# A change to a kernel

A Trainium2 kernel in raw Bass. Each change is traced through the code before it is run; then its result is given, and at the end why.

## The inputs

From the reference program:

~~~python
kernel_name = 'mk_seq_preln_d2_jaxref_r8_21b268'
~~~

The reference program's inputs, by name, type and shape:

~~~text
L0_attn_token_embeddings: float32 [8, 512, 128]
L0_attn_splat_positions: float32 [64, 128]
L0_attn_splat_log_scales: float32 [64]
L0_attn_splat_amplitudes: float32 [64]
L0_attn_Wv: float32 [128, 128]
L0_attn_Wo: float32 [128, 128]
L0_ffn_weight: float32 [128, 128]
L0_ffn_ln_gamma: float32 [128]
L0_ffn_ln_beta: float32 [128]
L1_attn_Wqa: float32 [128, 64]
L1_attn_Wqb: float32 [64, 128]
L1_attn_Wkva: float32 [128, 32]
L1_attn_Wkvb: float32 [32, 64]
L1_attn_Wout: float32 [128, 128]
L1_attn_bout: float32 [128]
L1_ffn_w_router: float32 [16, 128]
L1_ffn_gate_up_proj: float32 [16, 128, 512]
L1_ffn_down_proj: float32 [16, 256, 128]
L1_ffn_w_gate: float32 [256, 128]
L1_ffn_w_up: float32 [256, 128]
L1_ffn_w_down: float32 [128, 256]
~~~

## The kernel

This version passes the check below. Parts that the changes do not touch are left out, as marked.

~~~python
from contextlib import ExitStack
import numpy as np
import concourse.bass as bass
from concourse import mybir
F32, BF16 = mybir.dt.float32, mybir.dt.bfloat16
I32, U32 = mybir.dt.int32, mybir.dt.uint32
ALU = mybir.AluOpType
ACT = mybir.ActivationFunctionType
AX = mybir.AxisListType.X
REDUCE_ADD, REDUCE_MAX = bass.bass_isa.ReduceOp.add, bass.bass_isa.ReduceOp.max
P = 128
B, T = 8, 512
TILES = T // P
NSPLAT = 64
H, KVH, HD = 16, 4, 8
GRP = H // KVH
QC, KC = H * HD, KVH * HD
RC = QC + KC
NE, FE = 16, 256
LN_EPS, FFN_LN_EPS, EPS_BETA, EPS_SPLAT = 1e-5, 1e-3, 1e-5, 1e-8
QB = 128.0
MASKED = -1e30
CAP = B * T + P
ROW = 2 * P + 1
NOBODY = B * T
SLOTS = B * T // P + NE - 1
# ... lines 27 to 47 stand in the diff
    "UP0": [("UP0", 0)], "UP1": [("UP1", 0)], "GATE0": [("GATE0", 0)], "GATE1": [("GATE1", 0)],
    "ROUTER": [("ROUTER", 0), ("EXPERT_IN", 2)]}
ACT_STEPS = {n: [(n, 0)] for n in ("T2", "SPLITA", "SPLITB", "CT", "OT", "T3", "GATE0", "GATE1")} | {
    "Y": [("NORM2", 5)], "OUTP": [("NORM3", 6)], "ROUTER": [("ROUTER", 1), ("EXPERT_IN", 3)],
# ... lines 52 to 58 left out
    for kv in range(KVH):
# ... lines 60 to 69 left out
    for (kv, u), pieces in order.items():
# ... lines 71 to 89 left out
def bank_uses(name, b, kv=None):
    if isinstance(b, int) and (name, b) in HEAD:
# ... lines 92 to 96 left out
    off = {0: 1, None: None}.get(kv, 0) if name == "CT" else next(o for v in PLAN.values() for p, o in v if p == name)
    body = b - off
# ... lines 99 to 108 stand in the diff
        nonlocal at
        n = int(np.prod(shape[1:]))
        view = region[0:shape[0], at:at + n]
        at += n
        assert at <= region.shape[1], (at, region.shape)
        if len(shape) == 3:
            view = view.rearrange("p (a b) -> p a b", a=shape[1])
        elif len(shape) == 4:
            view = view.rearrange("p (a b c) -> p a b c", a=shape[1], b=shape[2])
        return view
    return tile
def build(nc, ins, out):
    ctx = ExitStack()
    with ctx:
        def sb(name, shape, dt=F32):
            return ctx.enter_context(nc.sbuf_tensor(name, shape, dt))
        def sem(name):
            return ctx.enter_context(nc.semaphore(name))
        x_d = ins["x"].rearrange("b (j p) f -> b p j f", p=P)
        out_rows = out.rearrange("b t f -> (b t) f")
# ... lines 129 to 135 stand in the diff
        down = zt[:, 0:B].rearrange("p b t -> p (b t)").rearrange("p (e c f) -> p e c f", e=NE, c=FE // P)
        stage = sb("stage", [P, W_RING * T])
        splat_tile, mixer_tile, expert_tile = carve(stage), carve(stage), carve(stage)
        turned = sb("turned", [P, 2800])
# ... lines 140 to 150 stand in the diff
            "wkva": [P, 32], "wkvb": [32, 2 * KC], "router": [NE, P],
            "wg": [P, 2, P], "wu": [P, 2, P], "wd": [P, FE]}.items()} | {
# ... lines 153 to 186 left out
        xn2, xt2 = sb("xn2", [P, TILES, P]), sb("xt2", [P, T])
        rot_c, rot_s = sb("rot_c", [P, 2, RC]), sb("rot_s", [P, 2, RC])
        rot, rest = sb("rot", [P, 2, RC]), sb("rest", [P, 2, RC])
# ... lines 190 to 201 stand in the diff
        a_et = [a_xt[i][0:NSPLAT] for i in lanes]
# ... lines 203 to 210 stand in the diff
        rden = sb("rden", [P, TILES, GRP])
        o_tok = [output_tile([P, TILES, P]) for i in two]
        o_t = output_tile([P, T])
# ... lines 214 to 222 left out
        rows = [sb(f"rows{i}", [P, TILES, ROW]) for i in two]
# ... lines 224 to 237 left out
        bank = [ctx.enter_context(nc.psum_tensor(f"bank{i}", [P, T], F32)) for i in range(8)]
        MAXB, SCB, AVB, PREB, POSTB = bank[0:2], bank[2:5], bank[5], bank[6], bank[7]
        names = """w_p w_small w_ffn w_attn w_moe w_rope w_experts
            const_pool const_dve ident_ready s_dve s_act s_pe1 s_copy1 s_pe2 s_copy2 beta_part beta_sum wq_ready
            x_loaded0 x_loaded1 x_loaded2 x_loaded3
# ... lines 243 to 252 stand in the diff
            d_out_ready scatter_turn out_sent0 out_sent1 out_sent2 out_sent3 out_sent4 out_sent5 out_sent6 out_sent7""".split()
# ... lines 254 to 256 left out
        def _(sp):
            load = lambda dst, src, sm: sp.dma_start(dst, src).then_inc(s[sm], 16)
# ... lines 259 to 276 left out
            for q in lanes:
                sp.wait_ge(s[f"x_loaded{q}"], 16)
                load(xres[:, LANES + q], x_d[LANES + q], f"x_loaded{q}")
            load(rope_c[:], ins["rope_c"], "w_rope")
            load(rope_s[:], ins["rope_s"], "w_rope")
# ... lines 282 to 323 stand in the diff
                body(i * 2 + 2, 0, i + 1)
            body(B - 1, 1, B // 2 - 1, nxt=False)
            sp.wait_ge(s["x2"], 8 * B)
            sp.dma_start(down[:], ins["down"].rearrange("e (c p) f -> p e c f", p=P)).then_inc(s["w_experts"], 16)
            sp.wait_ge(s["table"], 1)
            for e in range(NE):
                end = sp.value_load(base_i[0:1, e:e + 1], min_val=0, max_val=NE * CAP)
                sp.dma_start(rows_d[bass.ds(end, P), :], pad_rows[:]).then_inc(s["pads_sent"], 16)
            for i in two:
                sp.wait_ge(s[f"rows_sent{i}"], 16 * TILES * B // 2)
            sp.wait_ge(s["pads_sent"], 16 * (NE + 1))
            sp.wait_ge(s["table_ready"], 1)
            def load_slot(n, r, past, waits=True):
                at = sp.value_load(s_row[0:1, bass.ds(n, 1)], min_val=0, max_val=NE * CAP)
# ... lines 338 to 347 left out
            for r in range(OUT_R):
                sp.wait_ge(s[f"out_sent{r}"], 16 * len(range(r, SLOTS, OUT_R)))
        @block.gpsimd
        def _(pool):
            g = nc.gpsimd
            g.memset(ident[:], 0.0).then_inc(s["const_pool"], 1)
            g.memset(identb[:], 0.0).then_inc(s["const_pool"], 1)
# ... lines 355 to 369 stand in the diff
            g.iota(s_val[:, 0:1].bitcast(I32), pattern=[[0, 1]], base=0, channel_multiplier=1).then_inc(s["const_pool"], 1)
            g.memset(pad_rows[:], 0.0).then_inc(s["const_pool"], 1)
# ... lines 372 to 380 stand in the diff
                for q in lanes:
                    b = i * LANES + q
                    pool.wait_ge(s["a_arg"], b + 1)
                    root(f_rs[q][:, 1], f_rs[q][:, 0], "a_rstd")
            roots(0)
            for i in range(ROUNDS):
                if i + 1 < ROUNDS:
                    roots(i + 1)
                for q in lanes:
                    b = i * LANES + q
                    pool.wait_ge(s["a_arg2"], 2 * b + 2)
                    root(a_rs[q][:, 1], a_rs[q][:, 0], "a_rstd2")
                    pool.wait_ge(s["a_rstd2"], 2 * b + 1)
# ... lines 394 to 401 stand in the diff
                pool.wait_ge(s["rstd2"], 2 * b + 1)
                g.tensor_tensor(rs2[:, 3], rs2[:, 2], rs2[:, 1], ALU.mult).then_inc(s["rstd2"], 1)
            def xbias(b):
                pool.wait_ge(s["xn2_ready"], 4 * b + 4)
                xb = xres[:, b] if isinstance(b, int) else xres[:, bass.ds(b, 1)].rearrange("p a j f -> p (a j) f")
                g.tensor_tensor(xb, xb, bout_rows[:].unsqueeze(1).to_broadcast([P, TILES, P]), ALU.add)\
                 .then_inc(s["xbias"], 1)
            def add(b, hf):
                if not isinstance(b, int) or 2 * b + hf:
                    pool.wait_ge(s["rest_lo"], 2 * b + hf)
                pool.wait_ge(s["rope_mul"], 6 * b + 3 * hf + 3)
                g.tensor_tensor(rot[:], rot_c[:], rot_s[:], ALU.add).then_inc(s["rope_add"], 1)
# ... lines 414 to 417 left out
                g.tensor_tensor(rest[:], rot[:], parts[:, 2 * hf:2 * hf + 2, :, 0], ALU.subtract).then_inc(s["rest_lo"], 1)
# ... lines 419 to 422 left out
            def outp(b, par):
                pool.wait_ge(s["arg3"], 2 * b + 2)
                root(rs3[:, 1], rs3[:, 0], "rstd3")
                pool.wait_ge(s["rstd3"], 2 * b + 1)
                g.tensor_tensor(rs3[:, 3], rs3[:, 2], rs3[:, 1], ALU.mult).then_inc(s["rstd3"], 1)
            def down_scatter(b, par, j):
                if j == 0:
                    pool.wait_ge(s["post_free"], bank_uses("DOWN", b))
# ... lines 431 to 433 left out
                    g.tensor_tensor(idle_pool[:, 0:1], idle_pool[:, 1:2], idle_pool[:, 1:2], ALU.add)
# ... lines 435 to 440 stand in the diff
                for hf in two:
                    add(b, hf)
                    part_rest(b, hf)
                    part_low(b, hf)
            def body(b, par, prev=True, nxt=True):
                steps = steps_of(plan(prev, nxt)[0], POOL_STEPS)
                for kv in range(KVH):
                    for u in range(UNITS):
                        for step, name, off, _ in steps.get((kv, u), ()):
# ... lines 450 to 453 left out
                            elif step == "XBIAS":
                                xbias(b + 2)
                            elif step.startswith("SCATTER"):
# ... lines 457 to 462 stand in the diff
                body(i * 2 + 2, 0)
            body(B - 1, 1, nxt=False)
# ... lines 465 to 467 left out
            def scatter(n, r, past):
                pool.wait_ge(s["d_out_ready"], n + 1)
                pool.wait_ge(s["scatter_turn"], n)
                g.tensor_tensor(idle_pool[:, 2:3], idle_pool[:, 1:2], idle_pool[:, 1:2], ALU.add).then_inc(s["scatter_turn"], 1)
# ... lines 472 to 479 left out
        def _(act):
# ... lines 481 to 553 left out
            def split_a(b, n, par, past):
                act.wait_ge(s["pre_full"], n + 1)
                if not isinstance(b, int) or b > 0:
                    act.wait_ge(s[f"parts_stored{1 - par}"], 32 * (past + par))
                a.copy(qt[:, 0:2], PREB[:].bitcast(BF16).rearrange("p (c t) -> p c t", c=2)).then_inc(s["pre_free"], 1)
            def split_b(b, n):
                act.wait_ge(s["pre_full"], n + 1)
                both = PREB[:].bitcast(BF16)
                a.copy(qt[:, 2], both[:, 0:T])
# ... lines 563 to 569 stand in the diff
                a.copy(o_t[:], POSTB[:]).then_inc(s["post_free"], 1)
# ... lines 571 to 579 left out
            def av_copy(b, kv):
# ... lines 581 to 596 stand in the diff
                    t2(b, n)
                elif name in ("QKV0", "QKV1"):
# ... lines 599 to 605 left out
            def body(b, par, past, prev=True, nxt=True):
                steps = steps_of(plan(prev, nxt)[0], ACT_STEPS)
                before_prev = past + par - 1 if not isinstance(past, int) or prev else 0
                for kv in range(KVH):
                    for u in range(UNITS):
                        for step, name, off, n in steps.get((kv, u), ()):
# ... lines 612 to 633 left out
                            elif step == "T3":
                                t3(b - 1, post)
                            elif step == "ROUTER":
# ... lines 637 to 643 stand in the diff
            with act.Fori(0, B // 2 - 1) as i:
                body(i * 2 + 1, 1, i)
                body(i * 2 + 2, 0, i + 1)
            body(B - 1, 1, B // 2 - 1, nxt=False)
# ... lines 648 to 688 left out
        def _(dve):
            v = nc.vector
            v.memset(ones[:], 1.0).then_inc(s["const_dve"], 1)
            v.memset(onesb[:], 1.0).then_inc(s["const_dve"], 1)
            for i in two:
                v.memset(vv[i][:], 0.0).then_inc(s["const_dve"], 1)
            v.memset(small[:], 0.0).then_inc(s["const_dve"], 1)
            v.memset(idle[:], 0.0).then_inc(s["const_dve"], 1)
            dve.wait_ge(s["const_dve"], 6)
            small_s = lambda c: small[0:NSPLAT, c:c + 1]
# ... lines 699 to 705 stand in the diff
            dve.wait_ge(s["s_dve"], 3)
            v.tensor_reduce(small_s(3), squares[:], AX, ALU.add).then_inc(s["s_dve"], 1)
            v.tensor_scalar(scaled_p[:], w_in["p"][:], small_s(1), -2.0, ALU.mult, ALU.mult).then_inc(s["s_dve"], 1)
            v.tensor_scalar(diag_a[:], ident[0:NSPLAT, 0:NSPLAT], small_s(1), None, ALU.mult).then_inc(s["s_dve"], 1)
# ... lines 710 to 712 left out
            v.tensor_reduce(small[:, 8:9], w_in["wffn"][:], AX, ALU.add, apply_absolute_value=True).then_inc(s["beta_part"], 1)
# ... lines 714 to 734 left out
                    v.tensor_scalar(f_rs[q][:, 0], f_mv[q][:, :, 1], LN_EPS, None, ALU.add).then_inc(s["a_arg"], 1)
            def tables():
# ... lines 737 to 745 left out
                v.tensor_tensor(wq[:], wq_pos[:], wq_neg[:], ALU.subtract).then_inc(s["wq_ready"], 1)
                for k in two:
# ... lines 748 to 761 stand in the diff
            for i in range(ROUNDS):
# ... lines 763 to 804 left out
                    v.tensor_scalar(a_rs[q][:, 2], a_mv[q][:, :, 0], -1.0, None, ALU.mult).then_inc(s["a_arg2"], 1)
# ... lines 806 to 821 left out
                v.tensor_scalar(zc[:], z, zlim[:, 2:3], zlim[:, 3:4], ALU.min, ALU.max).then_inc(s["zclip"], 1)
# ... lines 823 to 835 left out
                v.tensor_scalar(rs2[:, 0], mv2[:, :, 1], LN_EPS, None, ALU.add).then_inc(s["arg2"], 1)
                v.tensor_scalar(rs2[:, 2], mv2[:, :, 0], -1.0, None, ALU.mult).then_inc(s["arg2"], 1)
            def qkv(b, par, n, hf):
# ... lines 839 to 844 left out
                v.tensor_tensor(rot_c[:], o[:, :, 0:RC], rope_c[:, tiles], ALU.mult).then_inc(s["rope_mul"], 1)
                for odd in two:
                    pair = lambda t, w: t.rearrange("p j (n two) -> p j n two", two=2)[:, :, :, w]
                    v.tensor_tensor(pair(rot_s[:], odd), pair(o[:, :, 0:RC], 1 - odd), pair(rope_s[:, tiles], odd), ALU.mult)\
                     .then_inc(s["rope_mul"], 1)
                v.tensor_copy(v_next[:, tiles], o[:, :, RC:RC + KC]).then_inc(s["pre_free"], 1)
            def values(b, par, n):
                dve.wait_ge(s["pre_free"], n)
                if not isinstance(b, int) or b >= 2:
# ... lines 854 to 873 stand in the diff
                o = POSTB[:].rearrange("p (j h c) -> p j h c", j=TILES, h=GRP)
                v.reciprocal(rden[:], o[:, :, :, HD]).then_inc(s["o_rden"], 1)
                dve.wait_ge(s["o_rden"], g + 1)
# ... lines 877 to 879 left out
            def outp(b, n):
                dve.wait_ge(s["post_full"], n + 1)
                dve.wait_ge(s["xbias"], b + 1)
                xb = xres[:, b] if isinstance(b, int) else xres[:, bass.ds(b, 1)].rearrange("p a j f -> p (a j) f")
                v.tensor_tensor(xb, POSTB[:].rearrange("p (j f) -> p j f", j=TILES), xb, ALU.add).then_inc(s["post_free"], 1)
            def stats3(b, half):
# ... lines 886 to 892 left out
                v.tensor_scalar(rs3[:, 0], mv3[:, :, 1], LN_EPS, None, ALU.add).then_inc(s["arg3"], 1)
                v.tensor_scalar(rs3[:, 2], mv3[:, :, 0], -1.0, None, ALU.mult).then_inc(s["arg3"], 1)
# ... lines 895 to 957 left out
            def body(b, par, past, prev=True, nxt=True):
                steps = steps_of(plan(prev, nxt)[0], DVE_STEPS)
                before_prev = past + par - 1 if not isinstance(past, int) or prev else 0
# ... lines 961 to 970 stand in the diff
                                y(b + 2, pre)
                            elif name in ("QKV0", "QKV1"):
# ... lines 973 to 1065 left out
            def d_slot(n, r, past):
                if not isinstance(n, int) or n + 1 < SLOTS:
                    d_step(n + 1, r + 1)
                if not isinstance(n, int) or n > 0:
                    back = (r - 1) % OUT_R
# ... lines 1071 to 1079 left out
            d_output(SLOTS - 1, (SLOTS - 1) % OUT_R, (SLOTS - 1) // OUT_R)
        @block.tensor
# ... lines 1082 to 1088 stand in the diff
            turn = lambda o, i: t.transpose(o, i, ident[0:i.shape[0], 0:i.shape[0]]).then_inc(s["s_pe1"], 1)
            turn(bank[0][:, 0:128], w_in["wv"][:])
# ... lines 1091 to 1108 left out
            def turn_tiles(dst, src, idn=None):
                for j in range(TILES):
                    last = t.transpose(dst[:, P * j:P * j + P], src(j), ident[:])
                return last
            with pe.Fori(0, ROUNDS) as i:
# ... lines 1114 to 1124 left out
                for q in lanes:
# ... lines 1126 to 1128 left out
                    for j in range(1, TILES):
                        last = t.transpose(bank[2 * q][:, NSPLAT * j:NSPLAT * j + NSPLAT], a_et[q][:, P * j:P * j + P],
# ... lines 1131 to 1162 left out
            def y(b, n):
                pre_bank(n)
                pe.wait_ge(s["zclip"], b + 1)
                for j in range(TILES):
                    last = mm(PREB[:, P * j:P * j + P], zc[:, P * j:P * j + P], wq[:])
# ... lines 1168 to 1172 left out
            def qkv(b, n, hf):
                pre_bank(n)
                for j in two:
                    c = P * (2 * hf + j)
                    last = mm(PREB[:, (RC + KC) * j:(RC + KC) * (j + 1)], xt2[:, c:c + P], wqkv[:])
                last.then_inc(s["pre_full"], 1)
            def split_a(b, n):
                pre_bank(n)
                pe.wait_ge(s["part_lo"], 2 * b + 2)
                both = PREB[:].bitcast(BF16)
                for c in two:
                    for j in range(TILES):
                        last = t.transpose(both[:, T * c + P * j:T * c + P * j + P], parts[:, j, 0:QC, c], identb[:])
                last.then_inc(s["pre_full"], 1)
            def split_b(b, n):
                pre_bank(n)
                both = PREB[:].bitcast(BF16)
                for j in range(TILES):
                    t.transpose(both[:, P * j:P * j + P], parts[:, j, 0:QC, 2], identb[:])
                for j in range(TILES):
                    last = t.transpose(both[0:3 * KC, T + P * j:T + P * j + P], parts[:, j, QC:RC].rearrange("p k c -> p (k c)"), identb[:])
                last.then_inc(s["pre_full"], 1)
            def ct(gb, kv, n):
                pre_bank(n)
# ... lines 1197 to 1203 stand in the diff
                pe.wait_ge(s["av_copied"], KVH * b + kv + 1)
# ... lines 1205 to 1208 left out
            def outp(b, n):
                post_bank(n)
                for j in range(TILES):
                    last = mm(POSTB[:, P * j:P * j + P], o_t[:, P * j:P * j + P], w_in["wout"][:])
# ... lines 1213 to 1217 left out
            def router(b, n):
                post_bank(n)
                for j in range(TILES):
                    last = mm(POSTB[:, NE * j:NE * j + NE], xt3[:, P * j:P * j + P], router_t[:])
# ... lines 1222 to 1225 left out
            def rank(b, n):
# ... lines 1227 to 1233 left out
                for k in range(TILES):
                    last = mm(POSTB[:, TILES * NE:(TILES + 1) * NE], onesb[:], onehot[:, k], k == 0, k == TILES - 1)
                last.then_inc(s["post_full"], 1)
            def down_shared(b, n):
                post_bank(n)
                pe.wait_ge(s["pre_free"], bank_uses("UP1", b))
                for j in range(TILES):
# ... lines 1241 to 1291 stand in the diff
                for u in HEAD_MAX.get((name, b), ()):
                    max_unit(0, 0, 0, 0, u)
# ... lines 1294 to 1296 left out
            def body(b, par, past, prev=True, nxt=True):
                order, _ = plan(prev, nxt)
                for kv in range(KVH):
                    for u in range(UNITS):
                        for name, off, n in order.get((kv, u), ()):
# ... lines 1302 to 1328 left out
                            elif name == "RANK":
                                rank(b - 1, post)
# ... lines 1331 to 1342 stand in the diff
                                av(*((b, par, kv - 1) if kv else (b - 1, 1 - par, KVH - 1)), ktile)
            body(0, 0, 0, prev=False)
            with pe.Fori(0, B // 2 - 1) as i:
# ... lines 1346 to 1354 stand in the diff
                if name == "OT":
                    ot(B - 1, 1, n)
                elif name == "OUTP":
# ... lines 1358 to 1387 left out
            def d_turn_inner(n, r):
# ... lines 1389 to 1391 left out
                for c in two:
                    last = t.transpose(bank[4 + r % 2][:, P * c:P * c + P], d_h[r % 2][:, P * c:P * c + P], ident[:])
                last.then_inc(s["d_ht_ps"], 1)
            def d_down(n, r, e):
# ... lines 1396 to 1398 left out
                for c in two:
                    last = mm(bank[6 + r % 2][:, 0:P], d_ht[r % 2][:, P * c:P * c + P],
# ... lines 1401 to 1458 left out
~~~

## The check

Each version is built for the chip and then run in the instruction-level simulator with its race detector on. The run must end, and the outputs must be finite and agree with the reference within bounds. A version can fail by a data race, a semaphore race, a deadlock, NaN or inf, wrong values, a read of memory that it has not written, or a refusal by the build. The simulator fills memory that was never written with NaN and refuses most reads of bytes that still belong to an earlier tile.

## Change 1, to the kernel above

~~~diff
--- before.py
+++ after.py
@@ -27,21 +27,30 @@
 OUT_R = 8
 FULL = (SLOTS - 2) // OUT_R
 LANES, ROUNDS = 4, B // 4
-MAX_UNITS = [(0, 0, 4), (1, 0, 2), (1, 2, 2)] + [(2, h, 1) for h in range(4)] + [(3, h, 1) for h in range(4)]
-SCORE_UNITS = [(0, h, 1) for h in range(4)] + [(1, h, 1) for h in range(4)] + [(2, 0, 2), (2, 2, 2), (3, 0, 4)]
+MAX_UNITS, SCORE_UNITS = [], []
+for pieces in ([(3, 0, 0, 512)], [(3, 1, 0, 512)], [(2, 0, 0, 384), (0, 0, 384, 128)], [(2, 1, 0, 384), (0, 1, 384, 128)],
+               [(1, 0, 0, 256), (1, 1, 256, 256)]):
+    MAX_UNITS += [(0, pieces), (1, pieces)]
+for pieces in ([(0, 0, 0, 512)], [(0, 1, 0, 512)], [(1, 0, 0, 384), (3, 0, 384, 128)], [(1, 1, 0, 384), (3, 1, 384, 128)],
+               [(2, 0, 0, 256), (2, 1, 256, 256)]):
+    SCORE_UNITS += [(1, pieces), (0, pieces)]
 UNITS = len(SCORE_UNITS)
-LAST_OF_TILE = [3, 7, 9, 10]
+HALF = P // 2
+SHIFT_ROW = 48
+SPLITS = ((0, 0), (1, 0), (2, 0), (0, 1), (1, 1), (0, 2))
+AV_ORDER = [0, 1, 3, 2]
+AV_NEEDS = {0: 4, 1: 8, 3: 8, 2: 10}
+AV_AT = {7: [(0, 0)], 1: [(1, 1), (1, 3)], 3: [(1, 2)]}
+AV_COPY_AT, CLIP_AT, VALUES_AT = 4, (1, 5), (0, 9)
+SC_BANKS = 3
 W_RING = UNITS
-AV_AT = {7: (0, 0), 10: (0, 1), 1: (1, 2), 2: (1, 3)}
-AV_COPY_AT, CLIP_AT, VALUES_AT = 3, (1, 5), (0, 9)
-SC_BANKS = 3
 PLAN = {
-    (0, 3): [("CT", 0)], (0, 5): [("SPLITA", 1)], (0, 6): [("AVT", -1)], (0, 8): [("SPLITB", 1), ("OT", -1)],
-    (0, 10): [("OUTP", -1)],
-    (1, 3): [("CT", 0)], (1, 6): [("AVT", 0)], (1, 7): [("Y", 2)], (1, 8): [("T3", -1)], (1, 10): [("ROUTER", -1)],
-    (2, 1): [("GATE0", -1)], (2, 2): [("UP0", -1)], (2, 4): [("CT", 0), ("GATE1", -1)], (2, 6): [("UP1", -1)],
-    (2, 8): [("T2", 2)], (2, 9): [("AVT", 0)], (2, 10): [("QKV0", 2)],
-    (3, 1): [("RANK", -1)], (3, 3): [("QKV1", 2)], (3, 4): [("DOWN", -1)], (3, 5): [("CT", 1)], (3, 7): [("AVT", 0)],
+    (0, 2): [("CT", 0)], (0, 3): [("SPLITA", 1)], (0, 4): [("SPLITB", 1)], (0, 6): [("AVT", -1)], (0, 8): [("OT", -1)],
+    (0, 9): [("OUTP", -1)],
+    (1, 2): [("CT", 0)], (1, 6): [("AVT", 0)], (1, 7): [("Y", 2)], (1, 8): [("T3", -1)], (1, 9): [("ROUTER", -1)],
+    (2, 1): [("GATE0", -1)], (2, 2): [("CT", 0), ("UP0", -1)], (2, 4): [("GATE1", -1)], (2, 5): [("UP1", -1)],
+    (2, 6): [("AVT", 0)], (2, 7): [("T2", 2)], (2, 9): [("QKV0", 2)],
+    (3, 1): [("RANK", -1)], (3, 2): [("CT", 1)], (3, 3): [("QKV1", 2)], (3, 4): [("DOWN", -1)], (3, 6): [("AVT", 0)],
 }
 DVE_STEPS = {n: [(n, 0)] for n in ("QKV0", "QKV1", "AVT", "RANK", "DOWN")} | {
     "Y": [("Y", 0), ("STATS2A", 1), ("STATS2B", 2)], "OUTP": [("OUTP", 0), ("STATS3A", 2), ("STATS3B", 4)],
@@ -99,10 +108,13 @@
     order, _ = plan(not isinstance(body, int) or body > 0, not isinstance(body, int) or body < B - 1)
     n = next(n for (slot, u), v in order.items() for p, o, n in v if p == name and (kv is None or CT_OF[slot] == kv))
     return (pre_use if name in PRE_PIECES else post_use)(body, n) + 1
-def prior(u, ring):
-    if u >= ring:
-        return 0, u - ring
-    return 1, max(v for v in range(UNITS) if v % ring == u)
+def score_bank(par, kv, u):
+    return (UNITS * (KVH * par + kv) + u) % SC_BANKS
+def score_units_back(par, kv, u):
+    at, around = UNITS * (KVH * par + kv) + u, 2 * KVH * UNITS
+    if at >= SC_BANKS:
+        return SC_BANKS
+    return at + around - max(v for v in range(around) if v % SC_BANKS == at % SC_BANKS)
 def carve(region):
     at = 0
     def tile(shape):
@@ -129,7 +141,6 @@
         rows_d = nc.dram_tensor("expert_rows", [NE * CAP + P, ROW], F32, kind="Internal").ap()
         q_d = [nc.dram_tensor(f"q_parts{i}", [3, QC, T], BF16, kind="Internal").ap() for i in range(2)]
         k_d = [nc.dram_tensor(f"k_parts{i}", [KC, 3, T], BF16, kind="Internal").ap() for i in range(2)]
-        c_d = [nc.dram_tensor(f"shift_parts{i}", [2, GRP, T], BF16, kind="Internal").ap() for i in range(2)]
         xres = sb("xres", [P, B + 1, TILES, P])
         zt = sb("zt", [P, B + 1, T])
         gate_up = sb("gate_up", [P, NE, 2 * FE])
@@ -140,11 +151,11 @@
         setup_tile, output_tile = carve(turned), carve(turned)
         two = range(2)
         ident, identb = sb("ident", [P, P]), sb("identb", [P, P], BF16)
-        causal = sb("causal", [P, P], BF16)
+        causal = sb("causal", [P, T])
         before = sb("before", [P, P], BF16)
         onesb, ones = sb("onesb", [P, P], BF16), sb("ones", [P, P])
         half = sb("half", [P, TILES])
-        causal_t = sb("causal_t", [P, P], BF16)
+        junk = sb("junk", [P, 2, T], BF16)
         idle, idle_pool = sb("idle", [P, 3]), sb("idle_pool", [P, 3])
         w_in = {n: setup_tile(s) for n, s in {
             "p": [NSPLAT, P], "wv": [P, P], "wo": [P, P], "wffn": [P, P], "wqa": [P, 64], "wqb": [64, P],
@@ -190,12 +201,12 @@
         parts = sb("parts", [P, TILES, RC, 3], BF16)
         qt = sb("qt", [P, 3, T], BF16)
         kt = sb("kt", [3 * KC, T], BF16)
-        q8 = [sb(f"q8_{i}", [P, H, T], BF16) for i in two]
+        q8 = [sb(f"q8_{i}", [P, H // 2, T], BF16) for i in two]
         k8 = [sb(f"k8_{i}", [P, KVH, T], BF16) for i in two]
         vv = [sb(f"vv{i}", [P, TILES, KVH, 32]) for i in two]
         v_next = sb("v_next", [P, TILES, KC])
-        late_tile = carve(q8[1][:].rearrange("p h t -> p (h t)").bitcast(F32))
-        lane_tile = [splat_tile, splat_tile, late_tile, late_tile]
+        late_tile = [carve(q8[i][:].rearrange("p h t -> p (h t)").bitcast(F32)) for i in two]
+        lane_tile = [splat_tile, splat_tile, *late_tile]
         a_xn = [lane_tile[i]([P, TILES, P]) for i in lanes]
         a_xt = [lane_tile[i]([P, T]) for i in lanes]
         a_sq = [lane_tile[i]([P, T]) for i in lanes]
@@ -203,8 +214,8 @@
         a_e = [lane_tile[i]([P, TILES, NSPLAT]) for i in lanes]
         a_gt = [lane_tile[i]([P, NSPLAT]) for i in lanes]
         a_m = [lane_tile[i]([NSPLAT, P + 1]) for i in lanes]
-        negmax = [sb(f"negmax{i}", [P, TILES, GRP]) for i in two]
-        shift = [sb(f"shift{i}", [P, TILES, 2, GRP], BF16) for i in two]
+        rowmax = [sb(f"rowmax{i}", [P, TILES, 2, 2]) for i in two]
+        shift = [sb(f"shift{i}", [P, TILES, 2, 2, 2], BF16) for i in two]
         shift_t = [sb(f"shift_t{i}", [2 * GRP, T], BF16) for i in two]
         w_ring = [mixer_tile([P, T]) for i in range(W_RING)]
         av_sb = [output_tile([P, T]) for i in two]
@@ -243,10 +254,10 @@
             a_stats a_rstd a_xn a_xt_ps a_xt a_d2_ps a_d2 a_e_ps a_e a_gt_ps a_gt a_et a_m_ps a_m a_o_ps a_den a_x1
             a_stats2 a_rstd2 a_zn a_zt_ps a_zt a_zmax zlim_part zlim_all zlim
             pre_full pre_free post_full post_free
-            zclip x2 arg2 arg3 a_arg a_arg2 q8_clear xbias rstd2 xn2_ready rope_mul v_ready rope_add part_hi rest_lo part_mid part_lo
+            zclip x2 arg2 arg3 a_arg a_arg2 xbias rstd2 xn2_ready rope_mul v_ready rope_add part_hi rest_lo part_mid part_lo
             parts_stored0 parts_stored1 parts_loaded0 parts_loaded1
-            max_ps max_done shift_split shift_stored0 shift_stored1 shift_loaded0 shift_loaded1
-            score_ps exp_done av_ps av_copied o_rden stats3 rstd3 xn3_ready
+            max_ps max_taken max_done shift_split shift_loaded0 shift_loaded1
+            score_ps exp_done mask_taken w_masked av_ps av_copied o_rden stats3 rstd3 xn3_ready
             route score_tanh expert_in tanh_g place_ready numbered
             rows_sent0 rows_sent1 pads_sent pad_ready table table_ps table_ready
             slot_in0 slot_in1 slot_in2 slot_in3 slot_in4 slot_in5 slot_in6 slot_in7 d_xt_ps d_xt_ready d_gu_ps d_tanh d_sg d_hid d_ht_ps d_ht_ready d_dn_ps
@@ -282,42 +293,41 @@
             load(gate_up[:], ins["gate_up"].rearrange("e p f -> p e f"), "w_experts")
             sp.wait_ge(s["pad_ready"], 1)
             sp.dma_start(rows_d[NE * CAP:NE * CAP + P, :], pad_rows[:]).then_inc(s["pads_sent"], 16)
-            sp.wait_ge(s["const_dve"], 12)
-            def parts_round_trip(b, par, past):
+            sp.wait_ge(s["const_pool"], 14)
+            def parts_to_rows(b, par, past):
                 sp.wait_ge(s["pre_free"], bank_uses("SPLITB", b))
                 st, ld = s[f"parts_stored{par}"], s[f"parts_loaded{par}"]
-                sp.wait_ge(ld, 12 * 16 * past)
+                sp.wait_ge(ld, 24 * 16 * past)
                 sp.dma_start(q_d[par].rearrange("c p t -> p c t"), qt[:]).then_inc(st, 16)
                 sp.dma_start(k_d[par].rearrange("c p t -> (c p) t"), kt[:]).then_inc(st, 16)
                 if not isinstance(b, int) or b >= 2:
                     sp.wait_ge(s["score_ps"], KVH * UNITS * (b - 1))
-                if isinstance(b, int) and b == 1:
-                    sp.wait_ge(s["q8_clear"], 1)
                 sp.wait_ge(st, 32 * past + 32)
-                for g, (qp, kp) in enumerate(((0, 0), (1, 0), (2, 0), (0, 1), (1, 1), (0, 2))):
-                    r = slice(HD * g, HD * g + HD)
-                    sp.dma_start(q8[par][r], q_d[par][qp].rearrange("(h d) t -> d h t", d=HD)).then_inc(ld, 16)
-                    sp.dma_start(k8[par][r], k_d[par][:, kp].rearrange("(h d) t -> d h t", d=HD)).then_inc(ld, 16)
-            def shift_round_trip(b, par, kv, groups):
+                for r in two:
+                    q_half = q_d[par].rearrange("c (j r d) t -> r c d j t", r=2, d=HD)[r]
+                    for g, (qp, kp) in enumerate(SPLITS):
+                        at = HALF * r + HD * g
+                        sp.dma_start(q8[par][at:at + HD], q_half[qp]).then_inc(ld, 16)
+                        sp.dma_start(k8[par][at:at + HD], k_d[par][:, kp].rearrange("(h d) t -> d h t", d=HD)).then_inc(ld, 16)
+            def shift_to_rows(b, par, kv, groups):
                 g = kv % 2
                 sp.wait_ge(s["pre_free"], bank_uses("CT", b, kv))
-                st, ld = s[f"shift_stored{g}"], s[f"shift_loaded{g}"]
-                sp.wait_ge(ld, 16 * groups)
-                sp.dma_start(c_d[g].rearrange("c h t -> (c h) t"), shift_t[g][:]).then_inc(st, 16)
-                sp.wait_ge(st, 16 * groups + 16)
+                ld = s[f"shift_loaded{g}"]
                 if kv == 0 and not (isinstance(b, int) and b < 2):
                     sp.wait_ge(s["score_ps"], KVH * UNITS * (b - 1))
-                sp.dma_start(q8[par][64:66, GRP * kv:GRP * kv + GRP, :], c_d[g]).then_inc(ld, 16)
-            parts_round_trip(0, 0, 0)
-            shift_round_trip(0, 0, 0, 0)
+                for r in two:
+                    at = HALF * r + SHIFT_ROW
+                    sp.dma_start(q8[par][at:at + 2, 2 * kv:2 * kv + 2, :], shift_t[g][GRP * r:GRP * r + GRP]).then_inc(ld, 16)
+            parts_to_rows(0, 0, 0)
+            shift_to_rows(0, 0, 0, 0)
             def body(b, par, past, nxt=True):
-                shift_round_trip(b, par, 1, 2 * b)
+                shift_to_rows(b, par, 1, 2 * b)
                 if nxt:
-                    parts_round_trip(b + 1, 1 - par, past + par)
-                shift_round_trip(b, par, 2, 2 * b + 1)
-                shift_round_trip(b, par, 3, 2 * b + 1)
+                    parts_to_rows(b + 1, 1 - par, past + par)
+                shift_to_rows(b, par, 2, 2 * b + 1)
+                shift_to_rows(b, par, 3, 2 * b + 1)
                 if nxt:
-                    shift_round_trip(b + 1, 1 - par, 0, 2 * b + 2)
+                    shift_to_rows(b + 1, 1 - par, 0, 2 * b + 2)
             body(0, 0, 0)
             with sp.Fori(0, B // 2 - 1) as i:
                 body(i * 2 + 1, 1, i)
@@ -355,15 +365,12 @@
             g.memset(causal[:], 0.0).then_inc(s["const_pool"], 1)
             g.memset(before[:], 0.0).then_inc(s["const_pool"], 1)
             g.memset(half[:], -0.5).then_inc(s["const_pool"], 1)
-            g.memset(causal_t[:], 0.0).then_inc(s["const_pool"], 1)
             g.memset(idle_pool[:], 0.0).then_inc(s["const_pool"], 1)
-            pool.wait_ge(s["const_pool"], 7)
-            for m, op, fill, cm, step in ((ident, ALU.not_equal, 1.0, 1, -1), (identb, ALU.not_equal, 1.0, 1, -1),
-                                          (causal, ALU.is_ge, MASKED, 1, -1), (before, ALU.is_ge, 1.0, 1, -1)):
-                g.affine_select(out=m[:], in_=m[:], compare_op=op, fill=fill, base=0, pattern=[[step, P]],
+            pool.wait_ge(s["const_pool"], 6)
+            for m, op, fill, cm, step in ((ident[:], ALU.not_equal, 1.0, 1, -1), (identb[:], ALU.not_equal, 1.0, 1, -1),
+                                          (causal[:, T - P:T], ALU.is_ge, MASKED, 1, -1), (before[:], ALU.is_ge, 1.0, 1, -1)):
+                g.affine_select(out=m, in_=m, compare_op=op, fill=fill, base=0, pattern=[[step, P]],
                                 channel_multiplier=cm).then_inc(s["ident_ready"], 1)
-            g.affine_select(out=causal_t[:], in_=causal_t[:], compare_op=ALU.is_ge, fill=MASKED, base=0, pattern=[[1, P]],
-                            channel_multiplier=-1).then_inc(s["ident_ready"], 1)
             g.iota(token_no[:], pattern=[[T, B], [P, TILES]], base=0, channel_multiplier=1).then_inc(s["const_pool"], 1)
             g.iota(s_tmp[:].bitcast(I32), pattern=[[CAP, NE]], base=0, channel_multiplier=0).then_inc(s["const_pool"], 1)
             g.iota(ended[:].bitcast(I32), pattern=[[-1, NE]], base=NE, channel_multiplier=0).then_inc(s["const_pool"], 1)
@@ -372,9 +379,9 @@
             g.iota(s_val[:, 1:2].bitcast(I32), pattern=[[0, 1]], base=NOBODY, channel_multiplier=0).then_inc(s["const_pool"], 1)
             pool.wait_ge(s["beta_part"], 1)
             g.partition_all_reduce(small[:, 9:10], small[:, 8:9], P, REDUCE_ADD).then_inc(s["beta_sum"], 1)
-            clear = lambda tile: g.memset(tile[:].bitcast(F32) if tile.dtype != F32 else tile[:], 0.0)
-            for tile in (k8[0], k8[1], q8[0]):
-                clear(tile).then_inc(s["const_pool"], 1)
+            for tile in k8:
+                g.memset(tile[:], -1.0).then_inc(s["const_pool"], 1)
+            unseen = g.to_reg(0.0)
             def root(dst, src, sm):
                 g.tensor_tensor(dst, src, half[:], ALU.pow).then_inc(s[sm], 1)
             def roots(i):
@@ -394,8 +401,6 @@
                     g.tensor_tensor(a_rs[q][:, 3], a_rs[q][:, 2], a_rs[q][:, 1], ALU.mult).then_inc(s["a_rstd2"], 1)
             pool.wait_ge(s["zlim_part"], 1)
             g.partition_all_reduce(zlim[:, 1:2], zlim[:, 0:1], P, REDUCE_MAX).then_inc(s["zlim_all"], 1)
-            pool.wait_ge(s["a_zt"], B)
-            clear(q8[1]).then_inc(s["q8_clear"], 1)
             def root2(b):
                 pool.wait_ge(s["arg2"], 2 * b + 2)
                 root(rs2[:, 1], rs2[:, 0], "rstd2")
@@ -435,6 +440,17 @@
                 g.indirect_dma_start(rows_d, bass.IndirectOffsetOnAxis(place_i[par][:, j:j + 1], 0), rows[par][:, j, :],
                                      None, bounds_check=NE * CAP - 1, oob_is_err=False)\
                  .then_inc(s[f"rows_sent{par}"], 16)
+            def mask(b, kv, u):
+                _, pieces = SCORE_UNITS[u]
+                pool.wait_ge(s["exp_done"], UNITS * (KVH * b + kv) + u + 1)
+                pool.sem_inc(s["mask_taken"])
+                if len(pieces) == 1:
+                    w = w_ring[u][:, 0:P]
+                else:
+                    w = w_ring[u][:].rearrange("p (k q) -> p k q", q=P)[:, 0:4:pieces[1][2] // P, :]
+                g.affine_select(out=w, in_=w, compare_op=ALU.is_ge, fill=unseen, base=0,
+                                pattern=[[0, len(pieces)], [1, P]] if len(pieces) > 1 else [[1, P]],
+                                channel_multiplier=-1).then_inc(s["w_masked"], 1)
             for b in two:
                 root2(b)
                 xbias(b)
@@ -457,6 +473,7 @@
                                 down_scatter(b - 1, 1 - par, int(step[7]))
                             else:
                                 {"ADD": add, "REST": part_rest, "LOW": part_low}[step](b + 2, int(name[3]))
+                        mask(b, kv, u)
             body(0, 0, prev=False)
             with pool.Fori(0, B // 2 - 1) as i:
                 body(i * 2 + 1, 1)
@@ -563,7 +580,7 @@
                 a.copy(kt[:], both[0:3 * KC, T:2 * T]).then_inc(s["pre_free"], 1)
             def ct(gb, kv, n, groups):
                 act.wait_ge(s["pre_full"], n + 1)
-                act.wait_ge(s[f"shift_stored{kv % 2}"], 16 * groups)
+                act.wait_ge(s[f"shift_loaded{kv % 2}"], 32 * groups)
                 a.copy(shift_t[kv % 2][:], PREB[:].bitcast(BF16)[0:2 * GRP, 0:T]).then_inc(s["pre_free"], 1)
             def ot(b, n):
                 act.wait_ge(s["post_full"], n + 1)
@@ -581,16 +598,13 @@
                 g = KVH * b + kv
                 act.wait_ge(s["av_ps"], 4 * g + 4)
                 a.copy(av_sb[kv % 2][:], AVB[:]).then_inc(s["av_copied"], 1)
-            def exp(b, kv, u):
-                ktile, h0, nh = SCORE_UNITS[u]
+            def exp(b, par, kv, u):
                 g = KVH * b + kv
                 act.wait_ge(s["score_ps"], UNITS * g + u + 1)
-                back, v = prior(u, W_RING)
-                if not (isinstance(b, int) and b == 0 and kv == 0) or back == 0:
-                    done = next(k for k, last in enumerate(LAST_OF_TILE) if v <= last) + 1
-                    act.wait_ge(s["av_ps"], 4 * (g - back) + done)
-                cols = nh * (T - P * ktile)
-                a.activation(w_ring[u % W_RING][:, 0:cols], SCB[u % SC_BANKS][:, 0:cols], ACT.Exp).then_inc(s["exp_done"], 1)
+                if not (isinstance(b, int) and b == 0 and kv == 0):
+                    used = max(AV_ORDER.index(k) for k, *_ in SCORE_UNITS[u][1]) + 1
+                    act.wait_ge(s["av_ps"], 4 * (g - 1) + used)
+                a.activation(w_ring[u][:], SCB[score_bank(par, kv, u)][:], ACT.Exp).then_inc(s["exp_done"], 1)
             for n, (name, b) in enumerate(HEAD):
                 if name == "T2":
                     norm2(b)
@@ -637,7 +651,7 @@
                                 router(b - 1)
                             elif step in ("GATE0", "GATE1"):
                                 gate(b - 1, post, int(name[4]))
-                        exp(b, kv, u)
+                        exp(b, par, kv, u)
                         if u == AV_COPY_AT and (prev or kv):
                             av_copy(*((b, kv - 1) if kv else (b - 1, KVH - 1)))
             body(0, 0, 0, prev=False)
@@ -699,7 +713,7 @@
             dve.wait_ge(s["s_act"], 1)
             dve.wait_ge(s["w_p"], 16)
             dve.wait_ge(s["w_small"], 64)
-            dve.wait_ge(s["ident_ready"], 5)
+            dve.wait_ge(s["ident_ready"], 4)
             v.tensor_tensor(squares[:], w_in["p"][:], w_in["p"][:], ALU.mult).then_inc(s["s_dve"], 1)
             v.tensor_scalar(small_s(1), small_s(0), -0.5, None, ALU.mult).then_inc(s["s_dve"], 1)
             v.tensor_tensor(small_s(4), amp[:], amp[:], ALU.mult).then_inc(s["s_dve"], 1)
@@ -748,14 +762,11 @@
                     v.memset(vv[k][:, :, :, HD:HD + 1], 1.0).then_inc(s["const_dve"], 1)
                 v.memset(xres[:, B], 1.0).then_inc(s["const_dve"], 1)
                 v.memset(zt[:, B], 0.0).then_inc(s["const_dve"], 1)
-                dve.wait_ge(s["const_pool"], 13)
+                dve.wait_ge(s["const_pool"], 12)
                 v.tensor_copy(e_start[:], s_tmp[:].bitcast(I32)).then_inc(s["s_dve"], 1)
                 v.tensor_copy(priority[:], ended[:].bitcast(I32)).then_inc(s["s_dve"], 1)
                 v.tensor_copy(slot_no[:], s_val[:, 0:1].bitcast(I32)).then_inc(s["s_dve"], 1)
                 v.tensor_copy(pad_rows[:, 2 * P:ROW].bitcast(I32), s_val[:, 1:2].bitcast(I32)).then_inc(s["pad_ready"], 1)
-                dve.wait_ge(s["const_pool"], 16)
-                for k in two:
-                    v.memset(k8[k][64:66], 1.0).then_inc(s["const_dve"], 1)
                 dve.wait_ge(s["s_dve"], 10)
                 v.tensor_copy(e_base[:], e_start[:]).then_inc(s["s_dve"], 1)
             front(0)
@@ -854,20 +865,23 @@
                     dve.wait_ge(s["av_ps"], 4 * KVH * (b - 1))
                 v.tensor_copy(vv[par][:, :, :, 0:HD], v_next[:].rearrange("p j (h d) -> p j h d", h=KVH)).then_inc(s["v_ready"], 1)
             def row_max(b, kv, u):
-                qtile, h0, nh = MAX_UNITS[u]
+                r, pieces = MAX_UNITS[u]
                 k = UNITS * (KVH * b + kv) + u
-                n = P * (qtile + 1)
+                if not isinstance(k, int) or k >= 2:
+                    dve.wait_ge(s["max_done"], k - 1)
                 dve.wait_ge(s["max_ps"], k + 1)
-                v.tensor_reduce(negmax[kv % 2][:, qtile, h0:h0 + nh],
-                                MAXB[(kv * UNITS + u) % 2][:, 0:nh * n].rearrange("p (h n) -> p h n", h=nh),
-                                AX, ALU.max, negate=True).then_inc(s["max_done"], 1)
+                dve.sem_inc(s["max_taken"])
+                for qtile, j, at, n in pieces:
+                    last = v.tensor_tensor_reduce(junk[:, r, at:at + n], MAXB[r][:, at:at + n], causal[:, T - n:T], 1.0, MASKED, ALU.add, ALU.max,
+                                                  rowmax[kv % 2][:, qtile, r, j:j + 1])
+                last.then_inc(s["max_done"], 1)
             def shift_parts(b, kv):
                 g = KVH * b + kv
                 dve.wait_ge(s["max_done"], UNITS * (g + 1))
-                nm, sh = negmax[kv % 2], shift[kv % 2]
-                v.tensor_copy(sh[:, :, 0], nm[:]).then_inc(s["shift_split"], 1)
+                most, sh = rowmax[kv % 2], shift[kv % 2]
+                v.tensor_copy(sh[:, :, :, 0], most[:]).then_inc(s["shift_split"], 1)
                 dve.wait_ge(s["shift_split"], 2 * g + 1)
-                v.tensor_tensor(sh[:, :, 1], nm[:], sh[:, :, 0], ALU.subtract).then_inc(s["shift_split"], 1)
+                v.tensor_tensor(sh[:, :, :, 1], most[:], sh[:, :, :, 0], ALU.subtract).then_inc(s["shift_split"], 1)
             def avt(b, par, kv, n):
                 g = KVH * b + kv
                 dve.wait_ge(s["post_full"], n + 1)
@@ -961,10 +975,10 @@
                 for kv in range(KVH):
                     for u in range(UNITS):
                         m = (b, kv + 2) if kv < 2 else (b + 1, kv - 2)
+                        if u == 0 and (kv < 3 or nxt):
+                            shift_parts(*((b, kv + 1) if kv < 3 else (b + 1, 0)))
                         if kv < 2 or nxt:
                             row_max(*m, u)
-                        if u == 0 and (kv < 3 or nxt):
-                            shift_parts(*((b, kv + 1) if kv < 3 else (b + 1, 0)))
                         for name, _, off, n in steps.get((kv, u), ()):
                             pre, post = pre_use(b, n), post_use(b, n)
                             if name == "Y":
@@ -1082,7 +1096,7 @@
         def _(pe):
             t = nc.tensor
             mm = lambda o, l, r, start=True, stop=True: t.matmul(o, l, r, start=start, stop=stop)
-            pe.wait_ge(s["ident_ready"], 5)
+            pe.wait_ge(s["ident_ready"], 4)
             pe.wait_ge(s["w_attn"], 16 * 8)
             pe.wait_ge(s["s_dve"], 7)
             pe.wait_ge(s["w_moe"], 64)
@@ -1197,7 +1211,7 @@
                 pe.wait_ge(s["shift_split"], 2 * (KVH * gb + kv) + 2)
                 both = PREB[:].bitcast(BF16)
                 for j in range(TILES):
-                    last = t.transpose(both[0:2 * GRP, P * j:P * j + P], shift[kv % 2][:, j], identb[:])
+                    last = t.transpose(both[0:2 * GRP, P * j:P * j + P], shift[kv % 2][:, j].rearrange("p r c j -> p (r c j)"), identb[:])
                 last.then_inc(s["pre_full"], 1)
             def avt(b, kv, n):
                 post_bank(n)
@@ -1241,51 +1255,62 @@
                     for c in two:
                         last = mm(POSTB[:, P * j:P * j + P], hid[:, c, P * j:P * j + P], down_t[:, c], c == 0, c == 1)
                 last.then_inc(s["post_full"], 1)
-            def max_unit(b, par, past, kv, u):
-                qtile, h0, nh = MAX_UNITS[u]
+            def max_waits(b, par, past, kv, u):
                 k = UNITS * (KVH * b + kv) + u
                 if kv == 0 and u == 0:
-                    pe.wait_ge(s[f"parts_loaded{par}"], 12 * 16 * past + 12 * 16)
+                    pe.wait_ge(s[f"parts_loaded{par}"], 24 * 16 * past + 24 * 16)
                 if not isinstance(k, int) or k >= 2:
                     pe.wait_ge(s["max_done"], k - 1)
-                n = P * (qtile + 1)
-                o = MAXB[(kv * UNITS + u) % 2]
-                for h in range(nh):
-                    q = q8[par][0:64, GRP * kv + h0 + h, P * qtile:P * qtile + P]
-                    mm(o[:, n * h:n * h + n], q, k8[par][0:64, kv, 0:n], True, False)
-                    last = mm(o[:, n * h + n - P:n * h + n], identb[:], causal[:], False, True)
-                last.then_inc(s["max_ps"], 1)
-            def score_unit(b, par, past, kv, u):
-                ktile, h0, nh = SCORE_UNITS[u]
+            def max_piece(par, kv, u, i):
+                r, pieces = MAX_UNITS[u]
+                qtile, j, at, n = pieces[i]
+                last = mm(MAXB[r][:, at:at + n], q8[par][HALF * r:HALF * r + SHIFT_ROW, 2 * kv + j, P * qtile:P * qtile + P],
+                          k8[par][HALF * r:HALF * r + SHIFT_ROW, kv, 0:n])
+                if i == len(pieces) - 1:
+                    last.then_inc(s["max_ps"], 1)
+            def score_waits(b, par, past, kv, u):
                 g = KVH * b + kv
                 if u == 0:
-                    pe.wait_ge(s[f"shift_loaded{kv % 2}"], 16 * (2 * b + kv // 2) + 16)
-                back, was = prior(u, SC_BANKS)
-                if not (isinstance(b, int) and b == 0 and kv == 0) or back == 0:
-                    pe.wait_ge(s["exp_done"], UNITS * (g - back) + was + 1)
-                n = T - P * ktile
-                o = SCB[u % SC_BANKS]
-                for h in range(nh):
-                    mm(o[:, n * h:n * h + n], k8[par][:, kv, P * ktile:P * ktile + P],
-                       q8[par][:, GRP * kv + h0 + h, P * ktile:T], True, False)
-                    last = mm(o[:, n * h:n * h + P], identb[:], causal_t[:], False, True)
-                last.then_inc(s["score_ps"], 1)
+                    pe.wait_ge(s[f"shift_loaded{kv % 2}"], 32 * (2 * b + kv // 2) + 32)
+                back = score_units_back(par, kv, u)
+                if not (isinstance(b, int) and b == 0 and UNITS * kv + u < SC_BANKS):
+                    pe.wait_ge(s["exp_done"], UNITS * g + u - back + 1)
+            def score_piece(par, kv, u, i):
+                r, pieces = SCORE_UNITS[u]
+                ktile, j, at, n = pieces[i]
+                rows = slice(HALF * r, HALF * r + SHIFT_ROW + 2)
+                last = mm(SCB[score_bank(par, kv, u)][:, at:at + n], k8[par][rows, kv, P * ktile:P * ktile + P],
+                          q8[par][rows, 2 * kv + j, P * ktile:T])
+                if i == len(pieces) - 1:
+                    last.then_inc(s["score_ps"], 1)
+            def max_unit(b, par, past, kv, u):
+                max_waits(b, par, past, kv, u)
+                for i in range(len(MAX_UNITS[u][1])):
+                    max_piece(par, kv, u, i)
+            def score_unit(b, par, past, kv, u):
+                score_waits(b, par, past, kv, u)
+                for i in range(len(SCORE_UNITS[u][1])):
+                    score_piece(par, kv, u, i)
+            def both_units(b, par, past, kv, u, mb, mpar, mpast, mkv):
+                max_waits(mb, mpar, mpast, mkv, u)
+                score_waits(b, par, past, kv, u)
+                for i in range(len(SCORE_UNITS[u][1])):
+                    max_piece(mpar, mkv, u, i)
+                    score_piece(par, kv, u, i)
             def av(b, par, kv, ktile):
                 g = KVH * b + kv
-                pe.wait_ge(s["exp_done"], UNITS * g + LAST_OF_TILE[ktile] + 1)
+                pe.wait_ge(s["w_masked"], UNITS * g + AV_NEEDS[ktile])
                 if ktile == 0:
                     if kv == 0:
                         pe.wait_ge(s["v_ready"], b + 1)
                     if not (isinstance(b, int) and b == 0 and kv == 0):
                         pe.wait_ge(s["av_copied"], g)
-                n = T - P * ktile
-                for u, (kt_, h0, nh) in enumerate(SCORE_UNITS):
-                    if kt_ != ktile:
-                        continue
-                    for h in range(nh):
-                        c = 32 * (h0 + h)
-                        last = t.matmul(AVB[c:c + 32, P * ktile:T], vv[par][:, ktile, kv], w_ring[u % W_RING][:, n * h:n * h + n],
-                                        start=ktile == 0, stop=ktile == TILES - 1)
+                for u, (r, pieces) in enumerate(SCORE_UNITS):
+                    for k, j, at, n in pieces:
+                        if k == ktile:
+                            c = 32 * (2 * j + r)
+                            last = t.matmul(AVB[c:c + 32, P * ktile:T], vv[par][:, ktile, kv], w_ring[u][:, at:at + n],
+                                            start=ktile == AV_ORDER[0], stop=ktile == AV_ORDER[-1])
                 last.then_inc(s["av_ps"], 1)
             for n, (name, b) in enumerate(HEAD):
                 {"Y": y, "T2": t2, "SPLITA": split_a, "SPLITB": split_b}[name](b, n) if name[0] != "Q" else qkv(b, n, int(name[3]))
@@ -1331,12 +1356,12 @@
                             elif name == "DOWN":
                                 down_shared(b - 1, post)
                         if kv < 2:
-                            max_unit(b, par, past, kv + 2, u)
+                            both_units(b, par, past, kv, u, b, par, past, kv + 2)
                         elif nxt:
-                            max_unit(b + 1, 1 - par, past + par, kv - 2, u)
-                        score_unit(b, par, past, kv, u)
-                        if u in AV_AT:
-                            before_this, ktile = AV_AT[u]
+                            both_units(b, par, past, kv, u, b + 1, 1 - par, past + par, kv - 2)
+                        else:
+                            score_unit(b, par, past, kv, u)
+                        for before_this, ktile in AV_AT.get(u, ()):
                             if not before_this:
                                 av(b, par, kv, ktile)
                             elif prev or kv:
@@ -1346,9 +1371,8 @@
                 body(i * 2 + 1, 1, i)
                 body(i * 2 + 2, 0, i + 1)
             body(B - 1, 1, B // 2 - 1, nxt=False)
-            for before_this, ktile in sorted(AV_AT.values()):
-                if before_this:
-                    av(B - 1, 1, KVH - 1, ktile)
+            for ktile in AV_ORDER[1:]:
+                av(B - 1, 1, KVH - 1, ktile)
             avt(B - 1, KVH - 1, post_use(B, 0))
             for name in TAIL:
                 n = tail_use(name)
~~~

### Trace

1. Hunks in order.
- Constants: 10 two-row-half units, AV_ORDER, AV_NEEDS, AV_AT, PLAN.
- `prior` gives way to `score_bank` and `score_units_back`. `c_d` goes.
- `causal` becomes fp32 [P, T]; `causal_t` goes; `junk` is new; q8 is halved; the late lanes alias q8[0] and q8[1].
- `rowmax` and `shift` are reshaped. Semaphores: out q8_clear, shift_stored0/1; in max_taken, mask_taken, w_masked.
- SP: 24 part loads, two shift loads per head group.
- Pool: fewer constants, k8 set to -1, new `mask`.
- ACT: `ct`, `exp`. DVE: `row_max`, `shift_parts`, counts, order.
- PE: `ct` transpose, `both_units`, `av`, tail.

2. Units. MAX gives r = 0,1,0,1,..., SCORE gives r = 1,0,1,0,.... Piece counts are 1,1,1,1,2,2,2,2,2,2 in both, so `both_units`, which loops over the score count, also covers every max piece. Max covers query tiles 3, 2, 0 for j=0 and j=1, and tile 1 for both; score covers key tiles 0, 1, 3, 2. All four tiles × two j × two r appear.

3. Constant counts. Pool memsets before the wait: ident, identb, causal, before, half, idle_pool = 6. Then token_no, s_tmp, ended, s_val 0, pad_rows, s_val 1 make 12, and two k8 make 14. These match the waits 6, 12 and 14. Four affine_selects match `ident_ready` 4. const_dve now ends at 6+2+2 = 10; no printed line waits for more. Omitted lines cannot be judged.

4. Does removing `sp.wait_ge(s["const_dve"], 12)` expose the ones in vv? PE's `av` waits `v_ready`, raised by a later DVE copy on a strict FIFO queue. The kernel already relies on a later operation's increment: `a.copy(qt[:, 2], ...)` carries none, and the kt copy signals for it.

5. Aliasing of q8. Each late lane takes a_xn 512, a_xt 512, a_sq 512, a_e 256, a_gt 64, a_m 129 = 1985 of 2048 fp32 columns. Is q8[0] overwritten while splat lanes still live? The first load waits for SPLITB's pre_free, behind Y's `zclip`, which rests on zlim over every batch. That follows all a_zt copies, the same point that formerly gated clearing q8[1]. w_ring is 10×512 = 5120, exactly `stage`. The expert tiles in `stage` are left out.

6. Rows of q8 and k8. `"c (j r d) t -> r c d j t"` puts head 2j'+r in half r; with j' = 2kv+j the head is 4kv+2j+r, and AV uses c = 32*(2j+r). Six splits fill rows 0..47 and 64..111. Rows 48,49 and 112,113 of k8 keep -1.0, and the positive maximum goes into the same q8 rows, so the product subtracts it. Max reads 48 rows, score 50; nothing unwritten is read. Loads: 2×6×2 = 24 per batch, matching 24*16.

7. Shift path. `sh[:, :, :, c]` is [P, TILES, r, j], like rowmax. The transpose flattens r,c,j, so rows 4r..4r+3 are (c,j). The DMA source is [4,512] and the destination [2,2,512]: equal counts, the same linear order, and partitions stepped only in dim 0 on each side. Might the builder refuse unequal shapes? The Trainium skill, in its account of DMA engine counts, treats each side's slowest dimension separately, which suits such a pair; whether the builder objects is not shown. This stays a modest risk.

8. Shift semaphores. Two DMAs give 32. ACT's `ct` waits 32*groups before overwriting shift_t, and SP issues the next pair only after that copy's pre_free. PE waits 32*(...)+32. No partial value of a later pair can satisfy an earlier wait: the full count is needed, as the Trainium skill asks.

9. `row_max`. One PSUM input plus one SBUF input is legal for VectorE, and rowmax is fp32. `causal[:, T-n:T]` ends with the diagonal block: partition q, p-k ≥ 0 kept, else -1e30. junk[r] was last written by unit k-2, and `max_done >= k-1` counts units 0..k-2. PE's reuse of MAXB[r] has the same bound, and UNITS is even, so parity holds across heads.
- shift_parts now precedes unit 0, but its maxima were issued a slot earlier, so nothing circular.
- Writing shift: old PE readers precede the max_ps that those maxima awaited.

10. Score banks. Cycle of 80 units: at 0 the last bank-0 use is 78, back 2; at 1 it is 79, back 2; at 2 it is 77, back 5. Middle units use 3. Batch 0 skips only its first three. ACT passes the same `par`.

11. Row tiles. Max and score run in opposite halves into different banks. A score bank passes to the other half only after exp_done; each MAXB has one half. So no two row tiles write one bank at once. Matmuls with start=True on separate columns accumulate nothing, so clearing bits harms nothing.

12. `mask`. Single piece: columns 0:128 are the diagonal. Pieces at 0 and 384: slice 0:4:3. At 0 and 256: 0:4:2. The value q-k ≥ 0 is kept, else 0. Large unmasked exponents are selected away, not multiplied. PE waits w_masked, which follows exp_done. The counts 4, 8, 8, 10 match units 0-3, 4-7, 8-9. `mask_taken` and `max_taken` have no waiters, so they cannot race.

13. AV and ring, slot g. Tile 0 at u=7 needs masks to unit 3 and the previous copy, which ACT makes at u=4 after tile 2 at PE's u=3. Exp 0 needs 1 AV, exp 4 needs 3 (issued u=1), exp 8 needs 4 (u=3). First slot: no wait. Last: the tail issues 1, 3, 2. First_mm falls on tile 0, which covers all columns per quadrant.

14. Does Pool's mask close a cycle with its other steps? AV at u=1 of the next slot needs masks through unit 7 of the slot before; Pool steps hang off pieces placed earlier. EXPERT_IN from (1,9)+3 = (2,2), as (1,10)+3 gave with 11 units. NORM3 (0,9)+6 = (1,5), before T3. NORM2 (1,7)+5 = (2,2), before T2. SP order CT, SPLITB, CT matches the plan. POOL_STEPS and HEAD_MAX are left out.

15. Weighing: no printed fault stands. The riskiest new access is Pool's in-place write to w_ring, closed by `pe.wait_ge(s["w_masked"], UNITS * g + AV_NEEDS[ktile])` and by exp's av_ps wait. What remains is builder acceptance (the unequal shift DMA, tensor_tensor_reduce) and unseen lines. The forecast is a pass.

Verdict before the run: it passes the check (chance of passing: 72 in 100).

### Result

The version passed the check. It also gave the right result on a Trainium2 chip.

## Why change 1 passed

A near version failed with a data race:

~~~text
RaceCondition: Single-core race (core 0)
WRITE(junk) without proper synchronization with prior op WRITE(junk) which is DVE instruction #376, but this WRITE is only synchronized with DVE instructions through #375.
Prior Instruction I-4287 : DVE TENSOR_TENSOR_REDUCE_ADD_MAX out=[dt.bfloat16@junk_set:[[512, 128], [1, 512]], dt.float32@rowmax0_set+12:[[16, 128], [1, 1]]] in=[dt.float32@bank0_set:[[512, 128], [1, 512]], dt.float32@causal_set:[[512, 128], [1, 512]], -1000000000000000000000000000000, 1] isa_opcode=174 verify=True op_name=TENSOR_TENSOR_REDUCE_ADD_MAX rd1_en=True subdim=0 shape=CustomDveShape.TTSS imm2=0.0 row=1 perf_max=0 stateful=False 
[cut]
~~~

From that version to this one:

~~~diff
--- before.py
+++ after.py
@@ -156,5 +156,5 @@
         onesb, ones = sb("onesb", [P, P], BF16), sb("ones", [P, P])
         half = sb("half", [P, TILES])
-        junk = sb("junk", [P, T], BF16)
+        junk = sb("junk", [P, 2, T], BF16)
         idle, idle_pool = sb("idle", [P, 3]), sb("idle_pool", [P, 3])
         w_in = {n: setup_tile(s) for n, s in {
@@ -867,8 +867,11 @@
             def row_max(b, kv, u):
                 r, pieces = MAX_UNITS[u]
-                dve.wait_ge(s["max_ps"], UNITS * (KVH * b + kv) + u + 1)
+                k = UNITS * (KVH * b + kv) + u
+                if not isinstance(k, int) or k >= 2:
+                    dve.wait_ge(s["max_done"], k - 1)
+                dve.wait_ge(s["max_ps"], k + 1)
                 dve.sem_inc(s["max_taken"])
                 for qtile, j, at, n in pieces:
-                    last = v.tensor_tensor_reduce(junk[:, 0:n], MAXB[r][:, at:at + n], causal[:, T - n:T], 1.0, MASKED, ALU.add, ALU.max,
+                    last = v.tensor_tensor_reduce(junk[:, r, at:at + n], MAXB[r][:, at:at + n], causal[:, T - n:T], 1.0, MASKED, ALU.add, ALU.max,
                                                   rowmax[kv % 2][:, qtile, r, j:j + 1])
                 last.then_inc(s["max_done"], 1)
~~~

The place that could most easily have broken is the throwaway output of `row_max`. Every `tensor_tensor_reduce` must write a full-size result that nobody reads.

In the near version all units wrote `junk[:, 0:n]`, and the only DVE wait in `row_max` was on `max_ps`. The message names two DVE writes of `junk`: the earlier is #376, and the later is ordered only through #375. The earlier one reads `bank0`, so it is an r = 0 unit; the later is likely the next unit, r = 1. Nothing in `row_max` made unit k wait for unit k-1's completion. The message shows that a DVE write over an earlier DVE write needs synchronization too.

This version gives each half its own columns, `junk[:, r, at:at + n]`, and waits `dve.wait_ge(s["max_done"], k - 1)`. `MAX_UNITS` alternates r = 0, 1, so the last writer of the same half is unit k-2. Value k-1 counts units 0 to k-2, and UNITS = 10 is even, so the alternation survives head changes. Within a unit the two pieces take disjoint `at` ranges, such as 0:384 and 384:512. The pair of changes orders each reuse and leaves one unit of slack.

The trace in hindsight. Step 9 decided it: it names unit k-2 as the last writer of `junk[r]` and matches it to `max_done >= k-1`. Step 15 ranked Pool's `w_ring` write as riskiest, while the near version fell on `junk`. The pass settles step 7's doubt about the [4,512] to [2,2,512] DMA and step 15's about `tensor_tensor_reduce`: the build took both, and the chip run was right. Step 2's recount holds: 1+1+1+1 and six twos in both lists. Steps 3, 5 and 14 lean partly on left-out lines (later waits, expert tiles, POOL_STEPS, HEAD_MAX), as they say.

To carry over. When a vector reduction that writes a discarded full-size output replaces one that did not, check that each rewrite of that scratch waits on the completion of its previous writer, even on the same engine, and that buffer count and wait distance agree.
